# Start-up load splitting, an early first projection, and a moved xT rounding step in the fp32r attention kernel

A Trainium2 kernel in raw Bass, reviewed for correctness before it was run.

## The reference

~~~python
import numpy as np
import jax
import jax.numpy as jnp
def _softmax(x, axis=-1):
    return jax.nn.softmax(x, axis=axis)
def _gelu(x):
    return jax.nn.gelu(x, approximate=True)
def _silu(x):
    return jax.nn.silu(x)
def _sigmoid(x):
    return jax.nn.sigmoid(x)
def _layernorm(x, axis=-1, eps=1e-05):
    m = jnp.mean(x, axis=axis, keepdims=True)
    v = jnp.var(x, axis=axis, keepdims=True)
    return (x - m) / jnp.sqrt(v + eps)
def _scatter_add(tgt, idx, src, axis=0):
    return tgt.at[idx].add(src)
def _segment_sum(src, seg, n):
    return jax.ops.segment_sum(src, seg, n)
kernel_name = 'mk_adj_resnorm_d1_adj_r2_a13a8f'
def setup_inputs(seed: int=0):
    np.random.seed(seed)
    _w = jnp.asarray
    def _rec_inputs():
        import jax
        import jax.numpy as jnp
        _gk = jax.random.key(seed)
        x = -0.0001538 + 1 * jax.random.normal(jax.random.fold_in(_gk, 1), (128, 128, 384), jnp.float32)
        _a = jax.random.bernoulli(jax.random.fold_in(_gk, 2), 0.0625, (128, 128, 128))
        _a = jnp.logical_or(_a, jnp.swapaxes(_a, -1, -2))
        _a = jnp.logical_or(_a, jnp.eye(128, dtype=bool))
        _af = _a.astype(jnp.float32)
        _af = _af * jax.random.uniform(jax.random.fold_in(_gk, 3), (128, 128, 128), jnp.float32, 0.05, 4.42607)
        adj = _af
        return (x, adj)
    x, adj = _rec_inputs()
    def _L0_gnn_setup():
        import jax, jax.numpy as jnp
        import numpy as np
        NUM_HEADS = 12
        HIDDEN = 384
        HEAD = HIDDEN // NUM_HEADS
        SCALE = HIDDEN ** (-0.5)
        key = jax.random.key(seed)
        ks = jax.random.split(key, 8)
        B, N = (16, 256)
        std = HIDDEN ** (-0.5)
        return {'x': jax.random.normal(ks[0], (B, N, HIDDEN), dtype=jnp.float32), 'encoding_bias': jax.random.normal(ks[1], (B, N, N), dtype=jnp.float32), 'Wq': jax.random.normal(ks[2], (HIDDEN, HIDDEN), dtype=jnp.float32) * std, 'Wk': jax.random.normal(ks[3], (HIDDEN, HIDDEN), dtype=jnp.float32) * std, 'Wv': jax.random.normal(ks[4], (HIDDEN, HIDDEN), dtype=jnp.float32) * std, 'bv': jax.random.normal(ks[5], (HIDDEN,), dtype=jnp.float32) * 0.01, 'Wo': jax.random.normal(ks[6], (HIDDEN, HIDDEN), dtype=jnp.float32) * std, 'bo': jax.random.normal(ks[7], (HIDDEN,), dtype=jnp.float32) * 0.01}
    _L0_gnn_all = _L0_gnn_setup()
    _L0_gnn_in = {k: v for k, v in _L0_gnn_all.items() if k in ('Wq', 'Wk', 'Wv', 'bv', 'Wo', 'bo')}
    del _L0_gnn_all
    return {'x': x, 'adj': adj, 'L0_gnn_Wq': _L0_gnn_in['Wq'], 'L0_gnn_Wk': _L0_gnn_in['Wk'], 'L0_gnn_Wv': _L0_gnn_in['Wv'], 'L0_gnn_bv': _L0_gnn_in['bv'], 'L0_gnn_Wo': _L0_gnn_in['Wo'], 'L0_gnn_bo': _L0_gnn_in['bo']}
def reference(x, adj, L0_gnn_Wq, L0_gnn_Wk, L0_gnn_Wv, L0_gnn_bv, L0_gnn_Wo, L0_gnn_bo):
    import jax
    import jax.numpy as jnp
    def _L0_gnn_ref(x, encoding_bias, Wq, Wk, Wv, bv, Wo, bo):
        import jax, jax.numpy as jnp
        import numpy as np
        NUM_HEADS = 12
        HIDDEN = 384
        HEAD = HIDDEN // NUM_HEADS
        SCALE = HIDDEN ** (-0.5)
        B, N, _ = x.shape
        q = (x @ Wq.T).reshape(B, N, NUM_HEADS, HEAD)
        k = (x @ Wk.T).reshape(B, N, NUM_HEADS, HEAD)
        v = (x @ Wv.T + bv).reshape(B, N, NUM_HEADS, HEAD)
        a = jnp.einsum('bnhd,bmhd->bhnm', q, k) * SCALE + encoding_bias[:, None, :, :]
        pad_mask = jnp.all(a == 0, axis=-1)
        a = jnp.where(pad_mask[..., None], -jnp.inf, a)
        a = jax.nn.softmax(a, axis=-1)
        a = jnp.nan_to_num(a)
        o = jnp.einsum('bhnm,bmhd->bnhd', a, v).reshape(B, N, HIDDEN)
        return o @ Wo.T + bo
    x = _layernorm(x + _L0_gnn_ref(x, adj, L0_gnn_Wq, L0_gnn_Wk, L0_gnn_Wv, L0_gnn_bv, L0_gnn_Wo, L0_gnn_bo), axis=-1)
    return x
_drawn_inputs = setup_inputs
def setup_inputs(seed=0):
    import zlib
    import numpy as np
    out = dict(_drawn_inputs(seed))
    spreads = {}
    factors = {'L0_gnn_bv': 5.273, 'L0_gnn_bo': 5.82}
    for name, (base, spread) in spreads.items():
        noise = np.random.default_rng([zlib.crc32(name.encode()), seed]).standard_normal(out[name].shape)
        drawn = base * np.exp(spread * noise) if base else spread * noise
        out[name] = jnp.asarray(drawn.astype(out[name].dtype))
    for name, factor in factors.items():
        out[name] = (out[name] * factor).astype(out[name].dtype)
    return out
~~~

## The kernel before

This version passed the check below.

~~~python
import concourse.bass as bass
from concourse import mybir
from contextlib import ExitStack
BATCH, N, HIDDEN, HEADS = 128, 128, 384, 12
HEAD = HIDDEN // HEADS
P = 128
CHUNKS = HIDDEN // P
ROWS = P // HEAD
QUAD = 4
QUADS = BATCH // QUAD
TOK = QUAD * N
QK = 2 * CHUNKS
HALF = HEADS // 2
SCALE = float(HIDDEN) ** -0.5
EPS = 1e-5
WARM_UP = 30
BIG = 3.0e38
LN_STEPS = 3
ATTEND_BANK = (0, 1, 1, 0)
W_PARTS = ([(slice(k * P, (k + 1) * P), SCALE) for k in range(CHUNKS)] +
           [(slice(i * HIDDEN, (i + 1) * HIDDEN), 1.0) for i in range(1, 4)])
MASK_STEPS = 6
PAIR = 2 * N
PAIR_QUADS = (QUADS - 1,)
LAST = QUADS - 1
TAIL = BATCH - 10
def pair_blocks(n):
    return 2 * (n % CHUNKS), 2 * (n % CHUNKS) + 1
def pair_tokens(n):
    return slice(PAIR * (n // CHUNKS), PAIR * (n // CHUNKS + 1))
def attention_kernel(nc, x, xT, adj, wq_t, wk_t, wv_t, wo_t, bv, bo, out):
    f32 = mybir.dt.float32
    f32r = mybir.dt.float32r
    ACT = mybir.ActivationFunctionType
    ALU = mybir.AluOpType
    AX = mybir.AxisListType
    ctx = ExitStack()
    with ctx:
        def sb(name, shape, dt=f32):
            return ctx.enter_context(nc.sbuf_tensor(name, shape, dt))
        def bank(name):
            return ctx.enter_context(nc.psum_tensor(name, [P, 512], f32))
        def sem(name):
            return ctx.enter_context(nc.semaphore(name))
        x_sb = [sb(f"x_sb{p}", [P, QUAD, HIDDEN]) for p in range(2)]
        adj_sb = [sb(f"adj_sb{p}", [P, QUAD, N]) for p in range(2)]
        xT_raw = sb("xT_raw", [P, CHUNKS, TOK])
        xT_hi = [sb(f"xT_hi{p}", [P, CHUNKS, TOK], f32r) for p in range(2)]
        xT_lo = [sb(f"xT_lo{p}", [P, CHUNKS, TOK], f32r) for p in range(2)]
        qkT = [sb(f"qkT{p}", [P, QK, TOK]) for p in range(2)]
        v_sb = [sb(f"v_sb{p}", [P, QUAD, HIDDEN]) for p in range(2)]
        neg_a = [sb(f"neg_a{p}", [P, HEADS, N]) for p in range(2)]
        neg_max = [sb(f"neg_max{p}", [P, HEADS]) for p in range(2)]
        row_sum = [sb(f"row_sum{p}", [P, HEADS]) for p in range(2)]
        probs = [sb(f"probs{p}", [P, HEADS, N]) for p in range(2)]
        fold = sb("fold", [P, HEADS, N // 2])
        neg_sum = sb("neg_sum", [P, HEADS])
        live = sb("live", [P, HEADS])
        inv_sum = sb("inv_sum", [P, HEADS])
        row_scale = sb("row_scale", [P, HEADS])
        pT = sb("pT", [P, HEADS, N])
        oT_hi = sb("oT_hi", [P, CHUNKS, N], f32r)
        oT_lo = sb("oT_lo", [P, CHUNKS, N], f32r)
        y_sb = sb("y_sb", [P, HIDDEN])
        stats = sb("stats", [P, 6])
        mean_var = sb("mean_var", [P, 2])
        var_eps = sb("var_eps", [P, 1])
        minus_half = sb("minus_half", [P, 1])
        inv_std = sb("inv_std", [P, 1])
        out_sb = sb("out_sb", [P, QUAD, HIDDEN])
        w_raw = sb("w_raw", [P, CHUNKS, 4 * HIDDEN])
        w_hi = sb("w_hi", [P, CHUNKS, 4 * HIDDEN], f32r)
        w_lo = sb("w_lo", [P, CHUNKS, 4 * HIDDEN], f32r)
        bv_sb = sb("bv_sb", [P, HIDDEN])
        bo_sb = sb("bo_sb", [P, HIDDEN])
        ident = sb("ident", [P, P])
        score_bank = [bank(f"score_bank{i}") for i in range(ROWS)]
        pT_bank = [bank(f"pT_bank{i}") for i in range(2)]
        turn_bank = [bank(f"turn_bank{i}") for i in range(2)]
        w_loaded = [sem(f"w_loaded_{name}") for name in "qkvo"]
        b_loaded = sem("b_loaded")
        xT_loaded = sem("xT_loaded")
        x_loaded = [sem(f"x_loaded{p}") for p in range(2)]
        adj_loaded = [sem(f"adj_loaded{p}") for p in range(2)]
        out_stored = [sem(f"out_stored{b}") for b in range(QUAD)]
        ident_steps = sem("ident_steps")
        w_hi_done = sem("w_hi_done")
        w_lo_done = sem("w_lo_done")
        xT_hi_done = sem("xT_hi_done")
        xT_lo_done = sem("xT_lo_done")
        qk_psum = sem("qk_psum")
        qk_done = sem("qk_done")
        v_psum = sem("v_psum")
        v_done = sem("v_done")
        scores_psum = sem("scores_psum")
        neg_a_done = sem("neg_a_done")
        exp_done = sem("exp_done")
        fold_done = sem("fold_done")
        mask_steps = sem("mask_steps")
        scale_done = sem("scale_done")
        probs_done = sem("probs_done")
        pT_psum = sem("pT_psum")
        pT_done = sem("pT_done")
        oT_psum = sem("oT_psum")
        oT_hi_done = sem("oT_hi_done")
        oT_lo_done = sem("oT_lo_done")
        y_psum = sem("y_psum")
        y_read = sem("y_read")
        ln_steps = sem("ln_steps")
        inv_std_done = sem("inv_std_done")
        out_done = sem("out_done")
        xb_done = sem("xb_done")
        block = ctx.enter_context(nc.Block())
        @block.sync
        def _(sp):
            for b in range(QUAD):
                sp.sem_inc(out_stored[b], 16)
            def load_x(q):
                sp.dma_start(x_sb[q % 2][:, :, :], x[bass.ds(QUAD * q, QUAD), :, :]
                             .rearrange("b n f -> n b f")).then_inc(x_loaded[q % 2], 16)
            def load_adj(q):
                sp.dma_start(adj_sb[q % 2][:, :, :], adj[bass.ds(QUAD * q, QUAD), :, :]
                             .rearrange("b n m -> n b m")).then_inc(adj_loaded[q % 2], 16)
            def load_xT(q):
                sp.dma_start(xT_raw[:, :, :], xT[bass.ds(q, 1), :, :, :]
                             .rearrange("q p c t -> p (q c) t")).then_inc(xT_loaded, 16)
            load_xT(0)
            for i, w in enumerate((wq_t, wk_t, wv_t, wo_t)):
                sp.dma_start(w_raw[:, :, i * HIDDEN:(i + 1) * HIDDEN],
                             w.rearrange("(c p) o -> p c o", p=P)).then_inc(w_loaded[i], 16)
            for vec, tile in ((bv, bv_sb), (bo, bo_sb)):
                sp.dma_start(tile[:, :], vec.rearrange("(a f) -> a f", a=1).broadcast_to([P, HIDDEN]))\
                  .then_inc(b_loaded, 16)
            load_adj(0)
            load_adj(1)
            sp.wait_ge(xT_lo_done, CHUNKS)
            load_xT(1)
            load_x(0)
            load_x(1)
            sp.wait_ge(xT_lo_done, 2 * CHUNKS)
            load_xT(2)
            for q in range(QUADS):
                for b in range(QUAD):
                    if b == 3 and q + 3 < QUADS:
                        sp.wait_ge(xT_lo_done, CHUNKS * (q + 3))
                        load_xT(q + 3)
                    sp.wait_ge(out_done, QUAD * q + b + 1)
                    sp.dma_start(out[bass.ds(QUAD * q + b, 1), :, :].rearrange("b n f -> n (b f)"),
                                 out_sb[:, b, :]).then_inc(out_stored[b], 16)
                    if b == 1 and q + 2 < QUADS:
                        sp.wait_ge(neg_a_done, 16 * q + 16)
                        load_adj(q + 2)
                if q + 2 < QUADS:
                    load_x(q + 2)
            for b in range(QUAD):
                sp.wait_ge(out_stored[b], 16 * (QUADS + 1))
        @block.tensor
        def _(pe):
            def split_product(dst, stat_hi, stat_lo, mov_hi, mov_lo):
                for c in range(CHUNKS):
                    nc.tensor.matmul(dst, stat_hi(c), mov_hi(c), start=(c == 0), stop=False)
                    nc.tensor.matmul(dst, stat_hi(c), mov_lo(c), start=False, stop=False)
                    last = nc.tensor.matmul(dst, stat_lo(c), mov_hi(c), start=False, stop=(c == CHUNKS - 1))
                return last
            def project_qk(q, n, turn):
                p = q % 2
                if q not in PAIR_QUADS:
                    split_product(turn_bank[turn][:, :],
                                  lambda c: w_hi[:, c, n * P:(n + 1) * P], lambda c: w_lo[:, c, n * P:(n + 1) * P],
                                  lambda c: xT_hi[p][:, c, :], lambda c: xT_lo[p][:, c, :]).then_inc(qk_psum, 1)
                    return
                tok = pair_tokens(n)
                for i, k in enumerate(pair_blocks(n)):
                    last = split_product(turn_bank[turn][:, i * PAIR:(i + 1) * PAIR],
                                         lambda c: w_hi[:, c, k * P:(k + 1) * P],
                                         lambda c: w_lo[:, c, k * P:(k + 1) * P],
                                         lambda c: xT_hi[p][:, c, tok], lambda c: xT_lo[p][:, c, tok])
                last.then_inc(qk_psum, 1)
            def project_v(t, turn):
                p, tok = (t // QUAD) % 2, slice((t % QUAD) * N, (t % QUAD + 1) * N)
                split_product(turn_bank[turn][:, 0:HIDDEN],
                              lambda c: xT_hi[p][:, c, tok], lambda c: xT_lo[p][:, c, tok],
                              lambda c: w_hi[:, c, 2 * HIDDEN:3 * HIDDEN],
                              lambda c: w_lo[:, c, 2 * HIDDEN:3 * HIDDEN]).then_inc(v_psum, 1)
            def scores(t):
                p, tok = (t // QUAD) % 2, slice((t % QUAD) * N, (t % QUAD + 1) * N)
                if t > 0:
                    pe.wait_ge(neg_a_done, 4 * t)
                for c in range(CHUNKS):
                    for r in range(ROWS):
                        row = slice(HEAD * r, HEAD * (r + 1))
                        last = nc.tensor.matmul(score_bank[r][:, c * N:(c + 1) * N], qkT[p][row, c, tok],
                                                qkT[p][row, CHUNKS + c, tok], start=True, stop=True)
                        if c == CHUNKS - 1:
                            last.then_inc(scores_psum, 1)
            def transpose_probs(t, pair):
                pe.wait_ge(probs_done, 2 * t + pair + 1)
                for r in range(2):
                    trio = 2 * pair + r
                    if pair == 1:
                        pe.wait_ge(pT_done, 4 * t + r + 1)
                    for c in range(CHUNKS):
                        last = nc.tensor.transpose(pT_bank[r][:, c * N:(c + 1) * N],
                                                   probs[t % 2][:, 3 * trio + c, :], ident[:, :])
                    last.then_inc(pT_psum, 1)
            def attend(t):
                p, b = (t // QUAD) % 2, t % QUAD
                pe.wait_ge(v_done, t + 1)
                pe.wait_ge(pT_done, 4 * t + 4)
                for c in range(CHUNKS):
                    for r in range(ROWS):
                        h = ROWS * c + r
                        last = nc.tensor.matmul(turn_bank[ATTEND_BANK[b]][HEAD * r:HEAD * (r + 1), c * N:(c + 1) * N],
                                                v_sb[p][:, b, HEAD * h:HEAD * (h + 1)],
                                                pT[:, CHUNKS * r + c, :], start=True, stop=True)
                last.then_inc(oT_psum, 1)
            def project_out(t):
                pe.wait_ge(oT_lo_done, t + 1)
                split_product(turn_bank[ATTEND_BANK[t % QUAD]][:, 0:HIDDEN],
                              lambda c: oT_hi[:, c, :], lambda c: oT_lo[:, c, :],
                              lambda c: w_hi[:, c, 3 * HIDDEN:4 * HIDDEN],
                              lambda c: w_lo[:, c, 3 * HIDDEN:4 * HIDDEN]).then_inc(y_psum, 1)
            def wait_y_read(t):
                pe.wait_ge(y_read, t + 2)
            def first_half(q):
                t, kn, ka = QUAD * q, QK * (q + 1), QK * (q + 2)
                wait_y_read(t - 1)
                attend(t)
                scores(t + 2)
                transpose_probs(t + 1, 0)
                pe.wait_ge(qk_done, kn + 3)
                project_v(t + 2, 1)
                project_out(t)
                transpose_probs(t + 1, 1)
                pe.wait_ge(v_done, t + 3)
                project_v(t + 3, 1)
                wait_y_read(t)
                project_qk(q + 1, 3, 0)
                pe.wait_ge(v_done, t + 4)
                attend(t + 1)
                scores(t + 3)
                transpose_probs(t + 2, 0)
                pe.wait_ge(qk_done, kn + 4)
                project_qk(q + 1, 4, 0)
                project_out(t + 1)
                transpose_probs(t + 2, 1)
                pe.wait_ge(qk_done, kn + 5)
                project_qk(q + 1, 5, 0)
            def second_half(q):
                t, kn, ka = QUAD * q, QK * (q + 1), QK * (q + 2)
                wait_y_read(t + 1)
                attend(t + 2)
                pe.wait_ge(qk_done, kn + 6)
                scores(t + 4)
                transpose_probs(t + 3, 0)
                project_v(t + 4, 0)
                project_out(t + 2)
                transpose_probs(t + 3, 1)
                pe.wait_ge(v_done, t + 5)
                project_v(t + 5, 0)
                pe.wait_ge(xT_lo_done, CHUNKS * (q + 3))
                wait_y_read(t + 2)
                project_qk(q + 2, 0, 1)
                pe.wait_ge(v_done, t + 6)
                attend(t + 3)
                scores(t + 5)
                transpose_probs(t + 4, 0)
                pe.wait_ge(qk_done, ka + 1)
                project_qk(q + 2, 1, 1)
                project_out(t + 3)
                transpose_probs(t + 4, 1)
                pe.wait_ge(qk_done, ka + 2)
                project_qk(q + 2, 2, 1)
            def last_graphs():
                t, k = TAIL, QK * LAST
                wait_y_read(t - 1)
                attend(t)
                pe.wait_ge(qk_done, k)
                scores(t + 2)
                transpose_probs(t + 1, 0)
                project_v(t + 2, 0)
                project_out(t)
                transpose_probs(t + 1, 1)
                pe.wait_ge(v_done, t + 3)
                project_v(t + 3, 0)
                pe.wait_ge(v_done, t + 4)
                attend(t + 1)
                scores(t + 3)
                transpose_probs(t + 2, 0)
                pe.wait_ge(xT_lo_done, CHUNKS * QUADS)
                wait_y_read(t)
                project_qk(LAST, 0, 1)
                project_out(t + 1)
                transpose_probs(t + 2, 1)
                wait_y_read(t + 1)
                attend(t + 2)
                scores(t + 4)
                transpose_probs(t + 3, 0)
                pe.wait_ge(qk_done, k + 1)
                project_v(t + 4, 1)
                project_out(t + 2)
                transpose_probs(t + 3, 1)
                pe.wait_ge(v_done, t + 5)
                project_qk(LAST, 1, 1)
                pe.wait_ge(qk_done, k + 2)
                attend(t + 3)
                scores(t + 5)
                transpose_probs(t + 4, 0)
                wait_y_read(t + 2)
                project_v(t + 5, 0)
                project_out(t + 3)
                transpose_probs(t + 4, 1)
                pe.wait_ge(v_done, t + 6)
                project_qk(LAST, 2, 0)
                wait_y_read(t + 3)
                attend(t + 4)
                pe.wait_ge(qk_done, k + 3)
                scores(t + 6)
                transpose_probs(t + 5, 0)
                project_v(t + 6, 0)
                project_out(t + 4)
                transpose_probs(t + 5, 1)
                pe.wait_ge(v_done, t + 7)
                project_qk(LAST, 3, 0)
                pe.wait_ge(qk_done, k + 4)
                attend(t + 5)
                scores(t + 7)
                transpose_probs(t + 6, 0)
                wait_y_read(t + 4)
                project_qk(LAST, 4, 1)
                project_out(t + 5)
                transpose_probs(t + 6, 1)
                pe.wait_ge(qk_done, k + 5)
                project_qk(LAST, 5, 1)
                pe.wait_ge(qk_done, k + 6)
                scores(t + 8)
                wait_y_read(t + 5)
                attend(t + 6)
                transpose_probs(t + 7, 0)
                project_v(t + 7, 1)
                project_out(t + 6)
                transpose_probs(t + 7, 1)
                scores(t + 9)
                attend(t + 7)
                transpose_probs(t + 8, 0)
                wait_y_read(t + 6)
                project_v(t + 8, 0)
                project_out(t + 7)
                transpose_probs(t + 8, 1)
                wait_y_read(t + 7)
                attend(t + 8)
                transpose_probs(t + 9, 0)
                project_v(t + 9, 0)
                project_out(t + 8)
                transpose_probs(t + 9, 1)
                attend(t + 9)
                project_out(t + 9)
            pe.wait_ge(ident_steps, 2)
            for _ in range(WARM_UP):
                nc.tensor.transpose(turn_bank[0][:, 0:P], ident[:, :], ident[:, :])
            pe.wait_ge(xT_lo_done, CHUNKS)
            for k in range(QK):
                if k <= CHUNKS:
                    pe.wait_ge(w_lo_done, k + 1)
                if k >= 2:
                    pe.wait_ge(qk_done, k - 1)
                project_qk(0, k, k % 2)
            pe.wait_ge(qk_done, QK)
            scores(0)
            pe.wait_ge(w_lo_done, len(W_PARTS))
            project_v(0, 0)
            project_v(1, 1)
            scores(1)
            pe.wait_ge(xT_lo_done, 2 * CHUNKS)
            pe.wait_ge(v_done, 2)
            project_qk(1, 0, 1)
            project_qk(1, 1, 0)
            pe.wait_ge(qk_done, QK + 1)
            project_qk(1, 2, 1)
            transpose_probs(0, 0)
            transpose_probs(0, 1)
            pe.wait_ge(qk_done, QK + 2)
            for q in range(LAST - 2):
                first_half(q)
                second_half(q)
            first_half(LAST - 2)
            last_graphs()
        @block.scalar
        def _(act):
            def keep_xT_hi(q, c):
                act.wait_ge(xT_loaded, 16 * q + 16)
                nc.scalar.activation(xT_hi[q % 2][:, c, :], xT_raw[:, c, :], ACT.Copy).then_inc(xT_hi_done, 1)
            def keep_w_hi(part):
                cols, factor = W_PARTS[part]
                act.wait_ge(w_loaded[cols.start // HIDDEN], 16)
                nc.scalar.activation(w_hi[:, :, cols], w_raw[:, :, cols], ACT.Copy, scale=factor)\
                    .then_inc(w_hi_done, 1)
            def keep_qk(q, n, turn):
                act.wait_ge(qk_psum, QK * q + n + 1)
                if q not in PAIR_QUADS:
                    nc.scalar.activation(qkT[q % 2][:, n, :], turn_bank[turn][:, :], ACT.Copy)\
                        .then_inc(qk_done, 1)
                    return
                blocks = pair_blocks(n)
                nc.scalar.activation(qkT[q % 2][:, blocks[0]:blocks[1] + 1, pair_tokens(n)],
                                     turn_bank[turn][:, :].rearrange("p (k n) -> p k n", k=2), ACT.Copy)\
                    .then_inc(qk_done, 1)
            def exp_trio(t, trio):
                act.wait_ge(neg_a_done, 4 * t + trio + 1)
                for u in range(CHUNKS * trio, CHUNKS * (trio + 1)):
                    last = nc.scalar.activation(probs[t % 2][:, u, :], neg_a[t % 2][:, u, :], ACT.Exp,
                                                bias=neg_max[t % 2][:, u:u + 1], scale=-1.0,
                                                accum_out=row_sum[t % 2][:, u:u + 1])
                last.then_inc(exp_done, 1)
            def keep_pT(t, trio):
                act.wait_ge(pT_psum, 4 * t + trio + 1)
                nc.scalar.activation(pT[:, CHUNKS * trio:CHUNKS * (trio + 1), :],
                                     pT_bank[trio % 2][:, 0:HIDDEN].rearrange("p (c n) -> p c n", c=CHUNKS),
                                     ACT.Copy).then_inc(pT_done, 1)
            def keep_oT_hi(t):
                act.wait_ge(oT_psum, t + 1)
                nc.scalar.activation(oT_hi[:, :, :],
                                     turn_bank[ATTEND_BANK[t % QUAD]][:, 0:HIDDEN]
                                     .rearrange("p (c n) -> p c n", c=CHUNKS),
                                     ACT.Copy).then_inc(oT_hi_done, 1)
            def graph(t):
                q, b = t // QUAD, t % QUAD
                turn = 1 - ATTEND_BANK[b]
                has_after = q + 2 < QUADS
                more, more2 = t + 1 < BATCH, t + 2 < BATCH
                tail = t >= TAIL
                if b == 1 and not tail:
                    keep_qk(q + 1, 3, turn)
                if b == 3 and not tail:
                    keep_qk(q + 2, 0, turn)
                keep_oT_hi(t)
                if more:
                    keep_pT(t + 1, 0)
                    keep_pT(t + 1, 1)
                if more2:
                    exp_trio(t + 2, 0)
                    exp_trio(t + 2, 1)
                if b == 1 and not tail:
                    keep_qk(q + 1, 4, turn)
                if b == 3 and not tail:
                    keep_qk(q + 2, 1, turn)
                if t == TAIL + 1:
                    keep_qk(LAST, 0, turn)
                if t == TAIL + 5:
                    keep_qk(LAST, 4, turn)
                if b == 1 and has_after:
                    keep_xT_hi(q + 2, 1)
                if more2:
                    exp_trio(t + 2, 2)
                if more:
                    keep_pT(t + 1, 2)
                    keep_pT(t + 1, 3)
                if more2:
                    exp_trio(t + 2, 3)
                if b == 0 and has_after:
                    act.wait_ge(v_psum, t + 4)
                    keep_xT_hi(q + 2, 0)
                if b == 1 and not tail:
                    keep_qk(q + 1, 5, turn)
                if b == 3 and not tail:
                    keep_qk(q + 2, 2, turn)
                if t == TAIL + 2:
                    keep_qk(LAST, 1, turn)
                if t == TAIL + 3:
                    keep_qk(LAST, 2, turn)
                if t == TAIL + 4:
                    keep_qk(LAST, 3, turn)
                if t == TAIL + 5:
                    keep_qk(LAST, 5, turn)
                if b == 1 and has_after:
                    keep_xT_hi(q + 2, 2)
            for c in range(CHUNKS):
                keep_xT_hi(0, c)
            for part in range(4):
                keep_w_hi(part)
            for k in range(QK):
                keep_qk(0, k, k % 2)
                if k < 2:
                    keep_w_hi(4 + k)
                if k >= CHUNKS:
                    keep_xT_hi(1, k - CHUNKS)
            for trio in range(4):
                exp_trio(0, trio)
            keep_qk(1, 0, 1)
            for trio in range(2):
                exp_trio(1, trio)
            keep_qk(1, 1, 0)
            keep_pT(0, 0)
            keep_pT(0, 1)
            keep_qk(1, 2, 1)
            keep_pT(0, 2)
            keep_pT(0, 3)
            for trio in range(2, 4):
                exp_trio(1, trio)
            for t in range(BATCH):
                graph(t)
        @block.vector
        def _(dve):
            def keep_xT_lo(q, c):
                dve.wait_ge(xT_hi_done, CHUNKS * q + c + 1)
                nc.vector.tensor_tensor(xT_lo[q % 2][:, c, :], xT_raw[:, c, :],
                                        xT_hi[q % 2][:, c, :].bitcast(f32), ALU.subtract).then_inc(xT_lo_done, 1)
            def keep_w_lo(part):
                dve.wait_ge(w_hi_done, part + 1)
                cols, factor = W_PARTS[part]
                nc.vector.scalar_tensor_tensor(out=w_lo[:, :, cols], in0=w_raw[:, :, cols],
                                               scalar=factor,
                                               in1=w_hi[:, :, cols].bitcast(f32), op0=ALU.mult,
                                               op1=ALU.subtract).then_inc(w_lo_done, 1)
            def keep_v(t, turn):
                dve.wait_ge(v_psum, t + 1)
                nc.vector.tensor_tensor(v_sb[(t // QUAD) % 2][:, t % QUAD, :], turn_bank[turn][:, 0:HIDDEN],
                                        bv_sb[:, :], ALU.add).then_inc(v_done, 1)
            def bias_trio(t, trio):
                q, b = t // QUAD, t % QUAD
                if b == 0 and trio == 0:
                    dve.wait_ge(adj_loaded[q % 2], 16 * (q // 2 + 1))
                dve.wait_ge(scores_psum, 4 * t + trio + 1)
                for c in range(CHUNKS):
                    u = CHUNKS * trio + c
                    last = nc.vector.tensor_tensor_reduce(
                        out=neg_a[t % 2][:, u, :], in0=score_bank[trio][:, c * N:(c + 1) * N],
                        in1=adj_sb[q % 2][:, b, :], scale=-1.0, scalar=BIG, op0=ALU.add, op1=ALU.min,
                        accum_out=neg_max[t % 2][:, u:u + 1])
                last.then_inc(neg_a_done, 1)
            def mask_sum(t, half):
                u = slice(HALF * half, HALF * (half + 1))
                dve.wait_ge(fold_done, 2 * t + half + 1)
                nc.vector.tensor_reduce(neg_sum[:, u], fold[:, u, :], AX.X, ALU.add).then_inc(mask_steps, 1)
            def mask_reciprocal(t, half):
                u = slice(HALF * half, HALF * (half + 1))
                dve.wait_ge(exp_done, 4 * t + 2 * half + 2)
                nc.vector.reciprocal(inv_sum[:, u], row_sum[t % 2][:, u]).then_inc(mask_steps, 1)
            def mask_live(t, half):
                u = slice(HALF * half, HALF * (half + 1))
                dve.wait_ge(mask_steps, MASK_STEPS * t + 3 * half + 1)
                nc.vector.tensor_tensor(live[:, u], neg_max[t % 2][:, u], neg_sum[:, u],
                                        ALU.logical_or).then_inc(mask_steps, 1)
            def mask_scale(t, half):
                u = slice(HALF * half, HALF * (half + 1))
                dve.wait_ge(mask_steps, MASK_STEPS * t + 3 * half + 3)
                nc.vector.tensor_tensor(row_scale[:, u], live[:, u], inv_sum[:, u], ALU.mult)\
                    .then_inc(scale_done, 1)
            def mask_half(t, half):
                for step in (mask_sum, mask_reciprocal, mask_live, mask_scale):
                    step(t, half)
            def keep_oT_lo(t):
                dve.wait_ge(oT_hi_done, t + 1)
                nc.vector.tensor_tensor(oT_lo[:, :, :],
                                        turn_bank[ATTEND_BANK[t % QUAD]][:, 0:HIDDEN]
                                        .rearrange("p (c n) -> p c n", c=CHUNKS),
                                        oT_hi[:, :, :].bitcast(f32), ALU.subtract).then_inc(oT_lo_done, 1)
            def residual(t):
                dve.wait_ge(xb_done, t + 1)
                dve.wait_ge(y_psum, t + 1)
                nc.vector.tensor_tensor(y_sb[:, :], turn_bank[ATTEND_BANK[t % QUAD]][:, 0:HIDDEN],
                                        x_sb[(t // QUAD) % 2][:, t % QUAD, :], ALU.add).then_inc(y_read, 1)
            def statistics(t):
                dve.wait_ge(y_read, t + 2)
                nc.vector.bn_stats(stats[:, :], y_sb[:, :]).then_inc(ln_steps, 1)
            def mean_variance(t):
                dve.wait_ge(ln_steps, LN_STEPS * t + 1)
                nc.vector.bn_aggr(mean_var[:, :], stats[:, :]).then_inc(ln_steps, 1)
            def add_eps(t):
                dve.wait_ge(ln_steps, LN_STEPS * t + 2)
                nc.vector.tensor_scalar(var_eps[:, :], mean_var[:, 1:2], EPS, None, ALU.add)\
                    .then_inc(ln_steps, 1)
            def normalise(t):
                dve.wait_ge(inv_std_done, t + 1)
                dve.wait_ge(out_stored[t % QUAD], 16 * (t // QUAD) + 16)
                nc.vector.tensor_scalar(out_sb[:, t % QUAD, :], y_sb[:, :], mean_var[:, 0:1], inv_std[:, 0:1],
                                        ALU.subtract, ALU.mult).then_inc(out_done, 1)
            def graph(t):
                q, b = t // QUAD, t % QUAD
                turn = 1 - ATTEND_BANK[b]
                has_after = q + 2 < QUADS
                more2 = t + 2 < BATCH
                bias_first = TAIL + 6 <= t < BATCH - 2
                if not bias_first:
                    keep_oT_lo(t)
                if more2:
                    for trio in range(4):
                        bias_trio(t + 2, trio)
                if bias_first:
                    keep_oT_lo(t)
                if b == 1 and has_after:
                    keep_xT_lo(q + 2, 0)
                if b == 2 and has_after:
                    keep_xT_lo(q + 2, 2)
                if b % 2 == 0 and t <= TAIL:
                    keep_v(t + 2, turn)
                if TAIL + 2 <= t <= TAIL + 4:
                    keep_v(t + 2, turn)
                if TAIL + 6 <= t < BATCH - 1:
                    keep_v(t + 1, turn)
                if more2:
                    mask_half(t + 2, 0)
                residual(t)
                statistics(t)
                mean_variance(t)
                add_eps(t)
                if b == 1 and has_after:
                    keep_xT_lo(q + 2, 1)
                if b % 2 == 0 and t <= TAIL:
                    keep_v(t + 3, turn)
                normalise(t)
                if more2:
                    mask_half(t + 2, 1)
            dve.sem_inc(y_read, 1)
            for c in range(CHUNKS):
                keep_xT_lo(0, c)
            for part in range(len(W_PARTS)):
                keep_w_lo(part)
            for c in range(CHUNKS):
                keep_xT_lo(1, c)
            dve.wait_ge(b_loaded, 32)
            for trio in range(4):
                bias_trio(0, trio)
            keep_v(0, 0)
            keep_v(1, 1)
            mask_half(0, 0)
            for trio in range(4):
                bias_trio(1, trio)
            mask_half(0, 1)
            mask_half(1, 0)
            mask_half(1, 1)
            for t in range(BATCH):
                graph(t)
        @block.gpsimd
        def _(pool):
            def add_bo(t):
                q = t // QUAD
                if t % QUAD == 0:
                    pool.wait_ge(x_loaded[q % 2], 16 * (q // 2 + 1))
                nc.gpsimd.tensor_tensor(x_sb[q % 2][:, t % QUAD, :], x_sb[q % 2][:, t % QUAD, :], bo_sb[:, :],
                                        ALU.add).then_inc(xb_done, 1)
            def fold_half(t, half):
                u = slice(HALF * half, HALF * (half + 1))
                pool.wait_ge(neg_a_done, 4 * t + 2 * half + 2)
                nc.gpsimd.tensor_tensor(fold[:, u, :], neg_a[t % 2][:, u, 0:N // 2],
                                        neg_a[t % 2][:, u, N // 2:N], ALU.add).then_inc(fold_done, 1)
            def scale_half(t, half):
                u = slice(HALF * half, HALF * (half + 1))
                pool.wait_ge(scale_done, 2 * t + half + 1)
                nc.gpsimd.tensor_tensor(probs[t % 2][:, u, :], probs[t % 2][:, u, :],
                                        row_scale[:, u].unsqueeze(2).broadcast_to([P, HALF, N]),
                                        ALU.mult).then_inc(probs_done, 1)
            def inverse_std(t):
                pool.wait_ge(ln_steps, LN_STEPS * t + 3)
                nc.gpsimd.tensor_tensor(inv_std[:, :], var_eps[:, :], minus_half[:, :], ALU.pow)\
                    .then_inc(inv_std_done, 1)
            def graph(t):
                if t + 2 < BATCH:
                    fold_half(t + 2, 0)
                    fold_half(t + 2, 1)
                    scale_half(t + 2, 0)
                inverse_std(t)
                if t + 1 < BATCH:
                    add_bo(t + 1)
                if t + 2 < BATCH:
                    scale_half(t + 2, 1)
            nc.gpsimd.memset(ident[:, :], 0.0).then_inc(ident_steps, 1)
            pool.wait_ge(ident_steps, 1)
            nc.gpsimd.affine_select(out=ident[:, :], in_=ident[:, :], compare_op=ALU.not_equal, fill=1.0,
                                    base=0, pattern=[[-1, P]], channel_multiplier=1).then_inc(ident_steps, 1)
            nc.gpsimd.memset(minus_half[:, :], -0.5).then_inc(ident_steps, 1)
            pool.wait_ge(ident_steps, 3)
            pool.wait_ge(b_loaded, 32)
            add_bo(0)
            for t in range(2):
                for half in range(2):
                    fold_half(t, half)
                for half in range(2):
                    scale_half(t, half)
            for t in range(BATCH):
                graph(t)
_OUT = "out_dram"
def kernel(x, adj, L0_gnn_Wq, L0_gnn_Wk, L0_gnn_Wv, L0_gnn_bv, L0_gnn_Wo, L0_gnn_bo):
    import numpy as np
    import concourse.bacc as bacc
    from concourse.bass_utils import run_bass_kernel_spmd
    x_quads = np.asarray(x).reshape(QUADS, QUAD, N, CHUNKS, P)
    arrays = {
        "x_dram": np.ascontiguousarray(x),
        "xT_dram": np.ascontiguousarray(x_quads.transpose(0, 4, 3, 1, 2)).reshape(QUADS, P, CHUNKS, TOK),
        "adj_dram": np.ascontiguousarray(adj),
        "wq_t_dram": np.ascontiguousarray(np.asarray(L0_gnn_Wq).T),
        "wk_t_dram": np.ascontiguousarray(np.asarray(L0_gnn_Wk).T),
        "wv_t_dram": np.ascontiguousarray(np.asarray(L0_gnn_Wv).T),
        "wo_t_dram": np.ascontiguousarray(np.asarray(L0_gnn_Wo).T),
        "bv_dram": np.ascontiguousarray(L0_gnn_bv), "bo_dram": np.ascontiguousarray(L0_gnn_bo),
    }
    nc = bacc.Bacc("TRN2", target_bir_lowering=False, num_devices=1)
    args = [nc.dram_tensor(name, a.shape, mybir.dt.from_np(a.dtype), kind="ExternalInput").ap()
            for name, a in arrays.items()]
    out = nc.dram_tensor(_OUT, (BATCH, N, HIDDEN), mybir.dt.float32, kind="ExternalOutput").ap()
    attention_kernel(nc, *args, out)
    r = run_bass_kernel_spmd(nc, [arrays], core_ids=[0])
    return r.results[0][_OUT]
~~~

## The change

The change aims to shorten the time before the first projection starts. The first quad's `xT` arrives as three chunk DMAs and `wq` as three column DMAs, each with its own semaphore. The scalar, vector and tensor engines then begin on chunk 0 and weight part 0 instead of waiting for whole tensors. The warm-up is cut to 24 transposes, and in the steady loop the rounding of `xT` chunk 1 moves from the second graph of a quad to the end of the first, beside chunk 0.

~~~diff
--- before.py
+++ after.py
@@ -12,9 +12,9 @@
 QK = 2 * CHUNKS
 HALF = HEADS // 2
 SCALE = float(HIDDEN) ** -0.5
 EPS = 1e-5
-WARM_UP = 30
+WARM_UP = 24
 BIG = 3.0e38
 LN_STEPS = 3
 ATTEND_BANK = (0, 1, 1, 0)
 W_PARTS = ([(slice(k * P, (k + 1) * P), SCALE) for k in range(CHUNKS)] +
@@ -76,9 +76,10 @@
         ident = sb("ident", [P, P])
         score_bank = [bank(f"score_bank{i}") for i in range(ROWS)]
         pT_bank = [bank(f"pT_bank{i}") for i in range(2)]
         turn_bank = [bank(f"turn_bank{i}") for i in range(2)]
-        w_loaded = [sem(f"w_loaded_{name}") for name in "qkvo"]
+        w_loaded = [sem(f"w_loaded{part}") for part in range(len(W_PARTS))]
+        first_loaded = [sem(f"first_loaded{c}") for c in range(CHUNKS)]
         b_loaded = sem("b_loaded")
         xT_loaded = sem("xT_loaded")
         x_loaded = [sem(f"x_loaded{p}") for p in range(2)]
         adj_loaded = [sem(f"adj_loaded{p}") for p in range(2)]
@@ -123,12 +124,23 @@
                              .rearrange("b n m -> n b m")).then_inc(adj_loaded[q % 2], 16)
             def load_xT(q):
                 sp.dma_start(xT_raw[:, :, :], xT[bass.ds(q, 1), :, :, :]
                              .rearrange("q p c t -> p (q c) t")).then_inc(xT_loaded, 16)
-            load_xT(0)
-            for i, w in enumerate((wq_t, wk_t, wv_t, wo_t)):
-                sp.dma_start(w_raw[:, :, i * HIDDEN:(i + 1) * HIDDEN],
-                             w.rearrange("(c p) o -> p c o", p=P)).then_inc(w_loaded[i], 16)
+            def load_first(c):
+                sp.dma_start(xT_raw[:, c, :], xT[0:1, :, c, :].rearrange("q p t -> p (q t)"))\
+                  .then_inc(first_loaded[c], 16)
+            def load_wq(k):
+                sp.dma_start(w_raw[:, :, k * P:(k + 1) * P],
+                             wq_t[:, k * P:(k + 1) * P].rearrange("(c p) o -> p c o", p=P)).then_inc(w_loaded[k], 16)
+            load_first(0)
+            load_wq(0)
+            load_first(1)
+            load_first(2)
+            load_wq(1)
+            load_wq(2)
+            for i, w in enumerate((wk_t, wv_t, wo_t)):
+                sp.dma_start(w_raw[:, :, (i + 1) * HIDDEN:(i + 2) * HIDDEN],
+                             w.rearrange("(c p) o -> p c o", p=P)).then_inc(w_loaded[CHUNKS + i], 16)
             for vec, tile in ((bv, bv_sb), (bo, bo_sb)):
                 sp.dma_start(tile[:, :], vec.rearrange("(a f) -> a f", a=1).broadcast_to([P, HIDDEN]))\
                   .then_inc(b_loaded, 16)
             load_adj(0)
@@ -221,8 +233,18 @@
                               lambda c: w_hi[:, c, 3 * HIDDEN:4 * HIDDEN],
                               lambda c: w_lo[:, c, 3 * HIDDEN:4 * HIDDEN]).then_inc(y_psum, 1)
             def wait_y_read(t):
                 pe.wait_ge(y_read, t + 2)
+            def project_first():
+                dst, cols = turn_bank[0][:, :], slice(0, P)
+                pe.wait_ge(w_lo_done, 1)
+                for c in range(CHUNKS):
+                    pe.wait_ge(xT_lo_done, c + 1)
+                    nc.tensor.matmul(dst, w_hi[:, c, cols], xT_hi[0][:, c, :], start=(c == 0), stop=False)
+                    nc.tensor.matmul(dst, w_hi[:, c, cols], xT_lo[0][:, c, :], start=False, stop=False)
+                    last = nc.tensor.matmul(dst, w_lo[:, c, cols], xT_hi[0][:, c, :], start=False,
+                                            stop=(c == CHUNKS - 1))
+                last.then_inc(qk_psum, 1)
             def first_half(q):
                 t, kn, ka = QUAD * q, QK * (q + 1), QK * (q + 2)
                 wait_y_read(t - 1)
                 attend(t)
@@ -357,10 +379,10 @@
                 project_out(t + 9)
             pe.wait_ge(ident_steps, 2)
             for _ in range(WARM_UP):
                 nc.tensor.transpose(turn_bank[0][:, 0:P], ident[:, :], ident[:, :])
-            pe.wait_ge(xT_lo_done, CHUNKS)
-            for k in range(QK):
+            project_first()
+            for k in range(1, QK):
                 if k <= CHUNKS:
                     pe.wait_ge(w_lo_done, k + 1)
                 if k >= 2:
                     pe.wait_ge(qk_done, k - 1)
@@ -387,13 +409,16 @@
             last_graphs()
         @block.scalar
         def _(act):
             def keep_xT_hi(q, c):
-                act.wait_ge(xT_loaded, 16 * q + 16)
+                if q == 0:
+                    act.wait_ge(first_loaded[c], 16)
+                else:
+                    act.wait_ge(xT_loaded, 16 * q)
                 nc.scalar.activation(xT_hi[q % 2][:, c, :], xT_raw[:, c, :], ACT.Copy).then_inc(xT_hi_done, 1)
             def keep_w_hi(part):
                 cols, factor = W_PARTS[part]
-                act.wait_ge(w_loaded[cols.start // HIDDEN], 16)
+                act.wait_ge(w_loaded[part], 16)
                 nc.scalar.activation(w_hi[:, :, cols], w_raw[:, :, cols], ACT.Copy, scale=factor)\
                     .then_inc(w_hi_done, 1)
             def keep_qk(q, n, turn):
                 act.wait_ge(qk_psum, QK * q + n + 1)
@@ -447,10 +472,8 @@
                 if t == TAIL + 1:
                     keep_qk(LAST, 0, turn)
                 if t == TAIL + 5:
                     keep_qk(LAST, 4, turn)
-                if b == 1 and has_after:
-                    keep_xT_hi(q + 2, 1)
                 if more2:
                     exp_trio(t + 2, 2)
                 if more:
                     keep_pT(t + 1, 2)
@@ -459,8 +482,9 @@
                     exp_trio(t + 2, 3)
                 if b == 0 and has_after:
                     act.wait_ge(v_psum, t + 4)
                     keep_xT_hi(q + 2, 0)
+                    keep_xT_hi(q + 2, 1)
                 if b == 1 and not tail:
                     keep_qk(q + 1, 5, turn)
                 if b == 3 and not tail:
                     keep_qk(q + 2, 2, turn)
@@ -473,11 +497,13 @@
                 if t == TAIL + 5:
                     keep_qk(LAST, 5, turn)
                 if b == 1 and has_after:
                     keep_xT_hi(q + 2, 2)
-            for c in range(CHUNKS):
-                keep_xT_hi(0, c)
-            for part in range(4):
+            keep_xT_hi(0, 0)
+            keep_w_hi(0)
+            keep_xT_hi(0, 1)
+            keep_xT_hi(0, 2)
+            for part in range(1, 4):
                 keep_w_hi(part)
             for k in range(QK):
                 keep_qk(0, k, k % 2)
                 if k < 2:
@@ -611,11 +637,13 @@
                 normalise(t)
                 if more2:
                     mask_half(t + 2, 1)
             dve.sem_inc(y_read, 1)
-            for c in range(CHUNKS):
-                keep_xT_lo(0, c)
-            for part in range(len(W_PARTS)):
+            keep_xT_lo(0, 0)
+            keep_w_lo(0)
+            keep_xT_lo(0, 1)
+            keep_xT_lo(0, 2)
+            for part in range(1, len(W_PARTS)):
                 keep_w_lo(part)
             for c in range(CHUNKS):
                 keep_xT_lo(1, c)
             dve.wait_ge(b_loaded, 32)
~~~

## The check

The check is the build for the chip, then a run in the instruction-level simulator with its race detector on. The run must end, and the outputs must be finite and agree with the reference within bounds. The ways it can end:

A. it passes
B. a data race: two accesses to the same memory (SBUF, PSUM or DRAM) that nothing orders, a PSUM bank conflict among them
C. a semaphore race: a wait that different increments can meet, or an increment or clear that is not ordered with a wait and can change what the wait sees
D. deadlock or hang: instructions wait on each other for ever, whether the build finds the cycle, the simulator stops, or the run times out
E. NaN or inf turns up in an output or on the way
F. wrong values: finite, but they differ from the reference by more than the check allows
G. a read of memory that was never written or still holds another tile's data, or an access out of bounds
H. the build refuses the kernel: no space, an operand or instruction that the hardware rules do not allow, or a check of the builder such as low-precision accumulation
I. the chip stops the program with an error

## The review, before the run

**`xT_loaded` count (riskiest).** Quad 0 no longer increments this semaphore.
- The first increment comes from `load_xT(1)`, and the wait became `act.wait_ge(xT_loaded, 16 * q)`. Quad 1 needs 16, quad 2 needs 32, and quad 31 needs 496.
- Loads issued are quads 1, 2 and then `q + 3` for q = 0..28. That is 31 loads and 496 in total.
- Each load is issued only after `xT_lo_done` shows the previous quad fully consumed. Two loads are never in flight on this semaphore, so no partial counts mix.

**`xT_raw` reuse.** `load_first(c)` writes three disjoint chunks, each on its own `first_loaded[c]`, waited at the full 16.
- `load_xT(1)` overwrites them after `sp.wait_ge(xT_lo_done, CHUNKS)`.
- That wait follows the DVE's read, which itself waits for `xT_hi_done`. The ACT read and the three DMA writes are therefore ordered before the overwrite.

**`w_raw` and `w_loaded`.** There are six parts and six semaphores.
- `load_wq(k)` signals `w_loaded[k]`, and wk, wv and wo signal `w_loaded[CHUNKS + i]`, i.e. 3, 4 and 5. `W_PARTS` has the same order, so `w_loaded[part]` matches the columns read.
- The DMA skill page's advice is one completion semaphore per transfer in flight. The new arrays follow it.
- DMA writes beside ACT reads of other columns are disjoint, as in the earlier version.

**`project_first`.** It waits `w_lo_done >= 1`, then `xT_lo_done >= c + 1` before each chunk.
- DVE order is `keep_xT_lo(0, 0)`, `keep_w_lo(0)`, `keep_xT_lo(0, 1)`, `keep_xT_lo(0, 2)`. Each counter still rises in index order, and both imply the matching hi write.
- The product order and the `start`/`stop` flags equal `split_product`, so values do not change. Pausing inside the group is harmless: nothing else writes `turn_bank[0]`.
- The warm-up transposes precede it in PE order, and `start=(c == 0)` discards their result. No semaphore counts the warm-ups.
- It adds one `qk_psum`. The loop over k = 1..5 adds five, so `QK * q + n + 1` still holds.
- k = 1 uses the unused bank 1. k = 2 reuses bank 0 after `qk_done >= 1`.
- The dropped `xT_lo_done >= CHUNKS` wait is replaced by the c = 2 wait before any later `project_qk(0, k, ...)`.

**Start-up progress.** ACT and DVE interleave in the same order, so neither waits on a later step of the other.
- `keep_w_hi(4)` follows `keep_qk(0, 0)`, which needs `w_lo_done` 1 and `xT_lo_done` 3.
- `keep_w_hi(5)` follows `keep_qk(0, 1)`, which needs `w_lo_done` 2.
- `keep_xT_hi(1, 0)` needs `load_xT(1)`, released by `xT_lo_done` 3. No cycle is found.

**Moved chunk 1 (least trust).** `xT_hi[q % 2][:, 1, :]` is now overwritten one graph earlier.
- Its last readers are `project_v` of quad q, ending with `project_v(t + 3, 1)`. `act.wait_ge(v_psum, t + 4)` stands before both chunk 0 and chunk 1, so all four are finished.
- Quad q's QK projections precede them in PE order, and the intervening q + 1 projections use the other buffer.
- `xT_hi_done` still rises in the order 0, 1, 2. The DVE consumes chunk 1 in graph b = 1, after the ACT write.
- The load wait was already required by chunk 0, so the move adds no new dependency.
- `project_v(t + 3, 1)` needs `pT_done` from `keep_pT(t + 1, 0)` and `keep_pT(t + 1, 1)`, which ACT issues earlier in the same graph.
- At the end, `has_after` stops at q = 29, t = 116. There `first_half(29)` still issues `project_v(119, 1)`.

**Shapes and resources.** `xT[0:1, :, c, :]` gives [1, 128, 512], rearranged to [128, 512], matching `xT_raw[:, c, :]`. The size-one merge has precedent in the output store. A `wq` third becomes [128, 3, 128] on both sides. No SBUF or PSUM is added. Semaphores rise by five to about 46, below the 256 on the core, of which some are reserved.

**Numerics and uninitialised reads.** The operands, scales and accumulation order are unchanged, and every chunk is loaded before it is read.

Chances: A 94%, B 2%, C 1%, D 1%, E 0.3%, F 0.5%, G 0.4%, H 0.7%, I 0.1%.

Forecast: A

## The result

The version passed the check. It also gave the right result on a Trainium2 chip.

## Which parts matter

Each of these was run through the same check:

- the change without its part at lines 225 to 362 (from `def first_half(q):`) of the kernel before: passed the check
- the change without its part at lines 391 to 395 (from `act.wait_ge(xT_loaded, 16 * q + 16)`) of the kernel before: deadlocked ("DeadlockException: Deadlock detected! / simulate(): machine quiescent with 41 timeline(s) still parked — deadlock: /   core 0 I-10711: parked on SemWait { wait: SyncWait { sync_type: semaphore, id: 110, ant_name: Some("xT_loaded"), wait_mode: sem_ge_imm, wait_value: Some(16), wait_reg: None }, receive_overhead_ns: 8 }")

## Why

The version holds because every wait whose meaning changed was matched again to its producer and its count.

**`xT_loaded`.** Quad 0 no longer signals it. `load_first(c)` signals `first_loaded[c]`, and the first increment of `xT_loaded` comes from `load_xT(1)`. The scalar engine therefore waits `act.wait_ge(first_loaded[c], 16)` for quad 0 and `act.wait_ge(xT_loaded, 16 * q)` afterwards. Quads 1 to 31 make 31 loads, 496 in total, and quad 31 waits for 496.

A run shows the slip. With the old waits kept, the run deadlocked on `xT_loaded` with `wait_value: Some(16)`.
- The old form `16 * q + 16` gives 16 only for q = 0. The waiter is therefore in quad 0's calls, of which `keep_xT_hi(0, 0)` is the scalar engine's first step.
- The first increment that could help is `load_xT(1)`. In the sync engine's code it and every later `load_xT` stand after `sp.wait_ge(xT_lo_done, CHUNKS)`.
- That wait needs three `keep_xT_lo(0, c)` on the vector engine, and each of those needs `xT_hi_done` from the parked scalar engine. The cycle is closed.

**`w_loaded`.** There are now six semaphores, and `act.wait_ge(w_loaded[part], 16)` matches the order of `W_PARTS`. With the old index, parts 0 to 2 would all wait on `w_loaded[0]`, so parts 1 and 2 could be read before their loads finished. The deadlocked run also kept this old index, but it stopped on `xT_loaded` and does not show the effect (not run by itself).

**`project_first`.** `pe.wait_ge(w_lo_done, 1)` covers weight part 0, and `pe.wait_ge(xT_lo_done, c + 1)` covers each chunk. The vector engine produces both in index order. The wait at c = 2 also replaces the removed `pe.wait_ge(xT_lo_done, CHUNKS)` for blocks 1 to 5.

With `project_first` left out and the old wait and loop back, the check passed. The split loads and the new engine order therefore do not depend on it. Removing the old wait without the per-chunk waits would leave block 0's matmuls on chunks 1 and 2 unordered with the writes of `xT_lo` (not run).

**Moved chunk 1.** `keep_xT_hi(q + 2, 1)` now runs one graph earlier, over the buffer of quad q.
- `act.wait_ge(v_psum, t + 4)` stands before it. The last reader, `project_v(t + 3, 1)`, supplies that count.
- Placed before that wait, the write would be unordered with the reads of `project_v(t + 3, 1)` (not run).
- Chunk order 0, 1, 2 is kept, which `xT_hi_done` needs because `keep_xT_lo` waits on a count.

**Reuse of `xT_raw`.** `sp.wait_ge(xT_lo_done, CHUNKS)` still stands before `load_xT(1)`, so all three first chunks have landed and been read.

The runs do not isolate the chunk 1 move, the split of the loads or the shorter warm-up. Those rest on reading the code plus the pass of the whole. No timing is shown, so whether the start became faster is not settled.

## On a chip

The version also gave the right result on a Trainium2 chip, so this case is not left to the simulator alone. One right run does not prove every timing: the Trainium skill's page "DMA: Bandwidth & Descriptors" says that two DMAs in flight on one semaphore can satisfy a wait before the earlier one has fully landed. By the code, the split loads avoid that, since each has its own semaphore and is waited for at the full 16.

## The review in hindsight

The forecast was right. The deciding step was the count on `xT_loaded`: the review noticed that "Quad 0 no longer increments this semaphore" and matched the loads against `16 * q` from quad 1 to quad 31. The run with the old waits confirms that this was the place to count first, since it deadlocked on exactly that semaphore.

The second useful step was "Start-up progress", which followed the scalar, vector and sync engines through the new order and noted that `load_xT(1)` is released by `xT_lo_done` 3. That is the link that closes the cycle under the old wait.

The review gave its least trust to the moved chunk 1. It closed that with `act.wait_ge(v_psum, t + 4)`, the right line. No run with that part left out is shown, so this rests on the code and the overall pass. The count of 46 semaphores is correct. No step in the review is contradicted by the runs.

## What to carry to other kernels

When a load is moved to a different semaphore, recount every wait on the old one: an offset such as `16 * q + 16` has to drop with the removed increment, or the first waiter may depend on a load that stands behind its own result. Trace the first trip across all engines in code order, because here the stale wait closed a cycle through three of them. When one DMA is split into several in flight, give each its own semaphore, as the DMA page advises, and index the waits to match.
